# A change to a kernel

A Trainium2 kernel in raw Bass. Each change is traced through the code before it is run; then its result is given, and at the end why.

## The inputs

The reference program's inputs, by name, type and shape:

~~~text
x: float32 [2, 512, 128]
cond_1024: float32 [2, 128]
itok_BxSx2_0_63: int32 [2, 512, 2]
mask_BxS_bk0: bool [2, 512]
L0_cond_W_ada: float32 [128, 768]
L0_cond_b_ada: float32 [768]
L0_cond_Wq: float32 [128, 128]
L0_cond_bq: float32 [128]
L0_cond_Wk: float32 [128, 128]
L0_cond_bk: float32 [128]
L0_cond_Wv: float32 [128, 128]
L0_cond_bv: float32 [128]
L0_cond_Wo: float32 [128, 128]
L0_cond_bo: float32 [128]
L0_cond_W1: float32 [128, 512]
L0_cond_b1: float32 [512]
L0_cond_W2: float32 [512, 128]
L0_cond_b2: float32 [128]
L1_cond_qkv_w: float32 [128, 384]
L1_cond_qkv_b: float32 [384]
L1_cond_proj_w: float32 [128, 128]
L1_cond_proj_b: float32 [128]
L1_cond_fc1_w: float32 [128, 512]
L1_cond_fc1_b: float32 [512]
L1_cond_fc2_w: float32 [512, 128]
L1_cond_fc2_b: float32 [128]
L1_cond_ada_w: float32 [128, 768]
L1_cond_ada_b: float32 [768]
L2_cond_w_scale: float32 [128, 128]
L2_cond_w_offset: float32 [128, 128]
L2_cond_wq: float32 [128, 128]
L2_cond_wk: float32 [128, 128]
L2_cond_wv: float32 [128, 128]
L2_cond_wo: float32 [128, 128]
L2_cond_mlp_ln_scale: float32 [128]
L2_cond_w1: float32 [128, 512]
L2_cond_w2: float32 [512, 128]
L3_cond_ada_w: float32 [128, 384]
L3_cond_ada_b: float32 [384]
L3_cond_ssm_w1: float32 [128, 128]
L3_cond_ssm_b1: float32 [128]
L3_cond_ssm_w2: float32 [128, 128]
L3_cond_ssm_b2: float32 [128]
L3_cond_bwd_w1: float32 [128, 128]
L3_cond_bwd_b1: float32 [128]
L3_cond_bwd_w2: float32 [128, 128]
L3_cond_bwd_b2: float32 [128]
L3_cond_ffada_w: float32 [128, 384]
L3_cond_ffada_b: float32 [384]
L3_cond_ff_w1: float32 [128, 256]
L3_cond_ff_b1: float32 [256]
L3_cond_ff_w2: float32 [256, 128]
L3_cond_ff_b2: float32 [128]
~~~

## The kernel

This version passes the check below. Parts that the changes do not touch are left out, as marked.

~~~python
from contextlib import ExitStack
import numpy as np
import concourse.bass as bass
from concourse import mybir
F32 = mybir.dt.float32
BF16 = mybir.dt.bfloat16
I32 = mybir.dt.int32
U8 = mybir.dt.uint8
ALU = mybir.AluOpType
ACT = mybir.ActivationFunctionType
AX_X = mybir.AxisListType.X
P = 128
NB, S, D, H, HD, FF = 2, 512, 128, 16, 8, 512
T = S // P
LAYERS = 3
CHAINS = LAYERS * NB
GROUPS = H // 4
SCORE_SCALE = [HD ** -0.5, HD ** -0.5, D ** -0.5]
EPS = [1e-5, 1e-6, 1e-5, 1e-6]
PARTS_Q = [0, 0, 0, 1, 1, 2]
PARTS_K = [0, 1, 2, 0, 1, 0]
MAX_ROW = 96
RING_P = 12
MOD = 14
V_BIAS, V_ONE, V_BQ, V_BK, V_BV, V_B1, V_LN2, V_SSM1, V_FF1, V_ZERO, V_N = 0, 14, [28, 31, 50], [29, 32, 50], [30, 33, 50], [34, 38, None], 42, 43, 45, 50, 51
W_Q, W_K, W_V, W_O, W_1, W_2 = 0, 128, 256, 384, 512, 1024
STRIDE = 17
LAG_B = 6
LAG_V = 1
def chain_of_job_layers(k):
    return k // NB, k % NB
def dense_items(k):
    layer = k // NB
    items = []
    if layer > 0:
        items += [("OT", 2), ("WO", 1), ("XH", 1), ("TR", 2), ("W1", 1), ("W2", 1)]
    if layer == LAYERS:
        items += [("XH", 1), ("TR", 2), ("MK", 1), ("W1S", 1), ("W2S", 1), ("XH", 1), ("TR", 2), ("W1F", 1), ("W2F", 1)]
        return items
    if layer == 0:
        items += [("ST", 1)]
    items += [("XH", 1), ("TR", 2), ("K", 1), ("Q", 1), ("V", 1)]
    if layer > 0:
        items += [("RK", 1), ("RQ", 1)]
    items += [("SQ", 1), ("DQK", 1)]
    return items
PLACES = (0, 2, 3)
def make_plan():
    last = STRIDE * (CHAINS - 1) + LAG_B + H + LAG_V + 1
    plan = [[[] for _ in PLACES] for _ in range(last + 60)]
    def put(at, item):
        plan[at // 3][at % 3].append(item)
        return at
    def put_job(k, at, items=None):
        for name, gap in items or dense_items(k):
            put(at, (name, k))
            at += gap
        return at
# ... lines 59 to 76 left out
def first_slot(q):
    return 1 + STRIDE * q
PLAN = make_plan()
SLOTS = len(PLAN)
def maxima_of(s):
    for q in range(CHAINS):
        if 0 <= s - first_slot(q) < H:
            return q, s - first_slot(q)
    return None
def exps_of(s):
    for q in range(CHAINS):
        n = s - first_slot(q) - LAG_B
        if 0 <= n < H:
            return GROUPS * q + n // 4, n % 4
    return None
def max_rows_of(s):
    for q in range(CHAINS):
        n = s - first_slot(q)
        if n in (4, 8, 12, 16):
            return GROUPS * q + n // 4 - 1
    return None
def uses_of_dense_bank(name):
    if name in ("ADA0", "ADA1", "OG", "OT", "WO", "TR", "W2", "W2S", "W2F", "K", "Q", "V", "RK", "RQ", "ANG"):
        return 1
    return {"W1": 4, "W1S": 2, "W1F": 2}.get(name, 0)
def number_uses():
    dense, tiles, stats, xg, count = {}, {}, {}, {}, {}
    nd = nt = 0
    for s in range(SLOTS):
        for i in range(4):
            if maxima_of(s):
                tiles[("max", s, i)] = nt
                nt += 1
            if i == 2 and max_rows_of(s) is not None:
                tiles[("rows", s)] = nt
                nt += 1
# ... lines 113 to 118 left out
DENSE_USE, TILE_USE = number_uses()
def walk():
    seen = {}
    for s in range(SLOTS):
        for i in range(4):
            items = []
            if i in PLACES:
                for item in PLAN[s][PLACES.index(i)]:
                    n = seen.get(item, 0)
                    seen[item] = n + 1
                    items.append((item[0], item[1], n))
            yield s, i, items
# ... lines 131 to 149 left out
NORM_NO, GATED_NO = norm_order()
GATE_OF = {("WO", 1): (0, 0), ("W2", 1): (0, 1), ("WO", 2): (1, 0), ("W2", 2): (1, 1), ("W2S", 3): (2, 0), ("W2F", 3): (2, 1)}
def next_gated(name, k):
    layer = k // NB
    if name == "WO" and layer in (1, 2):
        return "W2", k
    if name == "W2" and layer == 1:
        return "WO", k + 2
    if name == "W2" and layer == 3:
        return "W2S", k
    if name == "W2S":
        return "W2F", k
    return None
def build(nc, ins, y):
    ctx = ExitStack()
    with ctx:
        def sb(name, shape, dt=F32):
            return ctx.enter_context(nc.sbuf_tensor(name, shape, dt))
        def sem(name):
            return ctx.enter_context(nc.semaphore(name))
        x = sb("x", [P, NB, T, D])
        xg = sb("xg", [P, NB, T, D])
        q_stack = sb("q_stack", [P, NB, H, S], BF16)
        k_stack = sb("k_stack", [P, NB, H, S], BF16)
        v_ones = sb("v_ones", [P, NB, T, H, 32])
        probs = sb("probs", [P, RING_P, S])
# ... lines 176 to 184 left out
        pos_i = sb("pos_i", [2, NB, S], I32)
        pos_f = sb("pos_f", [2, NB, S])
        rot1 = sb("rot1", [P, NB, 2, S])
        rot2 = sb("rot2", [P, 2, S])
        mask_words = sb("mask_words", [P, NB, S // 4], I32)
        mask_row = mask_words[:, :, :].bitcast(U8)
        mask_col_words = sb("mask_col_words", [P, NB * T // 4], I32)
        mask_u8 = mask_col_words[:, :].bitcast(U8).rearrange("p (b t) -> p b t", b=NB)
        mask_col = sb("mask_col", [P, NB, T])
        cond = sb("cond", [P, NB])
        silu = sb("silu", [P, 4, NB])
        xhat = sb("xhat", [P, 2, T, D])
        hT = sb("hT", [P, 2, S])
        work = sb("work", [P, 6, S])
        hid = work[:, 0:4]
        parts = sb("parts", [P, 2, 3, S], BF16)
        oT_raw = sb("oT_raw", [P, S])
        o_tok = sb("o_tok", [P, T, D])
        oT = sb("oT", [P, S])
        rden = sb("rden", [P, T, 4])
        gated = work[:, 5].rearrange("p (t d) -> p t d", t=T)
        bst = sb("bst", [P, T, 6])
        mv = sb("mv", [P, 2, T, 2])
        rstd = sb("rstd", [P, 2, T])
        half = sb("half", [P, 5])
        mx = sb("mx", [P, 2, T, 4])
        mres = sb("mres", [P, 2, T, 4])
        mparts = sb("mparts", [P, 2, T, 3, 4], BF16)
        mrows = sb("mrows", [12, 2, S], BF16)
        ang, turns = work[:, 2], work[:, 3]
        pflat = probs[:, :, :].rearrange("p a b -> p (a b)")
        ada = pflat[:, 0:2560]
        rows = pflat[:, 2560:2560 + 13 * D]
        cwide = pflat[:, 4608:4608 + 4 * P].rearrange("p (a n) -> p a n", a=4)
        max_ps = ctx.enter_context(nc.psum_tensor("max_ps", [P, 2, S], F32))
        exp_ps = ctx.enter_context(nc.psum_tensor("exp_ps", [P, 3, S], F32))
        pv_ps = ctx.enter_context(nc.psum_tensor("pv_ps", [P, S], F32))
        dense_ps = ctx.enter_context(nc.psum_tensor("dense_ps", [P, 2, S], F32))
        x_in = [sem(f"x{b}_in") for b in range(NB)]
        small_in, ada0_in, ada1_in, rows_in = sem("small_in"), sem("ada0_in"), sem("ada1_in"), sem("rows_in")
        w_in = [sem(f"w{n}_in") for n in range(LAYERS + 1)]
        late_in = sem("late_in")
        stack_zero = [sem(f"stack_zero{b}") for b in range(NB)]
        v_set = [sem(f"v_set{b}") for b in range(NB)]
        zeros_set, ones_set = sem("zeros_set"), sem("ones_set")
        stacked = [sem(f"stacked{b}") for b in range(NB)]
        tile_full, tile_free = sem("tile_full"), sem("tile_free")
        max_split = sem("max_split")
        rows_in_stack = [sem(f"rows_in_stack{n}") for n in range(2)]
        shifted, exp_done, quad_done, quad_out = sem("shifted"), sem("exp_done"), sem("quad_done"), sem("quad_out")
        v_ready, o_ready = sem("v_ready"), sem("o_ready")
        dense_full = sem("dense_full")
        res_read, ang_read = sem("res_read"), sem("ang_read")
        cond_ready, silu_exp, mod_ready = sem("cond_ready"), sem("silu_exp"), sem("mod_ready")
        gates_full, gates_ready, gate_b_ready = sem("gates_full"), sem("gates_ready"), sem("gate_b_ready")
        id_ready, pos_ready, ang_ready, sincos = sem("id_ready"), sem("pos_ready"), sem("ang_ready"), sem("sincos")
        stats_ready, rstd_ready, xhat_ready, h_ready, h_masked = sem("stats_ready"), sem("rstd_ready"), sem("xhat_ready"), sem("h_ready"), sem("h_masked")
        qk_ready, cos_done, roped, split_k, split_q = sem("qk_ready"), sem("cos_done"), sem("roped"), sem("split_k"), sem("split_q")
        oT_ready, hid_ready, xg_ready, y_ready, y_out = sem("oT_ready"), sem("hid_ready"), sem("xg_ready"), sem("y_ready"), sem("y_out")
        dve_step, pool_step = sem("dve_step"), sem("pool_step")
        def use(item):
            return DENSE_USE[item]
        def bank(n):
            return dense_ps[:, n % 2, :]
        def h_item(k, c):
            return NORM_NO[(k, c)]
        MLP = {"W1": (4, 0), "W1S": (2, 1), "W1F": (2, 2)}
        def mlp_weights(name, layer):
            if name in ("W1", "W2"):
                t = w[layer - 1]
                return t[:, W_1:W_1 + FF], t[:, W_2:W_2 + FF]
            t = w[LAYERS]
            return (t[:, 0:256], t[:, 256:512]) if name in ("W1S", "W2S") else (t[:, 512:768], t[:, 768:1024])
        def norm_of(name, k):
            layer = k // NB
            if layer == 0:
                return NORM_NO[(k, 0)]
            if name == "W1":
                return NORM_NO[(k, 0)]
            if name == "W1F":
                return NORM_NO[(k, 2)]
            return NORM_NO[(k, 1)]
# ... lines 267 to 275 left out
                n = DENSE_USE[(name, k, c)]
                if name in ("WO", "W2", "W2S", "W2F"):
                    residuals += 1
                    residual_no[(name, k)] = residuals
                for j in range(uses_of_dense_bank(name)):
                    read_of[n + j] = {
                        "ADA0": (mod_ready, 1), "ADA1": (mod_ready, 2), "V": (v_ready, k + 1),
                        "TR": (h_ready, NORM_NO.get((k, c), 0) + 1), "K": (qk_ready, 2 * k + 1), "Q": (qk_ready, 2 * k + 2),
                        "OT": (oT_ready, k - NB + 1), "OG": (o_ready, k + 1), "ANG": (ang_read, k + 1),
                        "RK": (roped, 2 * (k - NB) + 1), "RQ": (roped, 2 * (k - NB) + 2),
                    }.get(name) or ((hid_ready, hid_no[(name, k)] - MLP[name][0] + j + 1) if name in MLP else (res_read, residuals))
        block = ctx.enter_context(nc.Block())
        @block.sync
        def _(sp):
            sp.dma_start(x[:, 0], ins["x"][0].rearrange("(t p) d -> p t d", p=P)).then_inc(x_in[0], 16)
            sp.dma_start(cond[:, :], ins["cond"]).then_inc(small_in, 16)
            sp.dma_start(vec[:, :], ins["vec"]).then_inc(small_in, 16)
            sp.dma_start(ident[:, :], ins["ident"]).then_inc(small_in, 16)
            sp.dma_start(ada[:, 0:768], ins["ada"][:, 0:768]).then_inc(ada0_in, 16)
            sp.dma_start(w[0][:, 0:512], ins["w0"][:, 0:512]).then_inc(w_in[0], 16)
            sp.dma_start(x[:, 1], ins["x"][1].rearrange("(t p) d -> p t d", p=P)).then_inc(x_in[1], 16)
            sp.dma_start(ada[:, 768:2560], ins["ada"][:, 768:2560]).then_inc(ada1_in, 16)
            sp.dma_start(rows, ins["rows"].to_broadcast([P, 13 * D])).then_inc(rows_in, 16)
            def stack(k, which, target, of_part, split_done):
                layer, b = chain_of_job_layers(k)
                sp.wait_ge(split_done, k + 1)
                for r, part in enumerate(of_part):
                    sp.dma_start(target[8 * r:8 * r + 8, b], parts[:, which, part, :]).then_inc(stacked[b], 16)
            for s, i, items in walk():
                if i == 3 and max_rows_of(s) is not None:
                    G = max_rows_of(s)
                    b = (G // GROUPS) % NB
                    sp.wait_ge(tile_free, TILE_USE[("rows", s)] + 1)
                    for part in range(3):
                        sp.dma_start(q_stack[MAX_ROW + part:MAX_ROW + part + 1, b, 4 * (G % GROUPS):4 * (G % GROUPS) + 4, :],
                                     mrows[4 * part:4 * part + 4, G % 2, :]).then_inc(rows_in_stack[G % 2], 16)
                for name, k, c in items:
                    if name == "DQK":
                        if k < NB:
                            sp.wait_ge(stack_zero[k], 2)
                        stack(k, 0, k_stack, PARTS_K, split_k)
                        stack(k, 1, q_stack, PARTS_Q, split_q)
                        if k == 0:
                            sp.dma_start(w[0][:, 512:1536], ins["w0"][:, 512:1536]).then_inc(w_in[0], 16)
                            sp.dma_start(turn[:, :, :], ins["turn"]).then_inc(late_in, 16)
                            sp.dma_start(freq[:, :], ins["freq"]).then_inc(late_in, 16)
                            sp.dma_start(pos_i[:, :, :], ins["pos"]).then_inc(late_in, 16)
                            sp.dma_start(rot2[:, :, :], ins["rot2"]).then_inc(late_in, 16)
                            for b in range(NB):
                                sp.dma_start(mask_words[:, b, :], ins["mask_row"][b:b + 1, :].to_broadcast([P, S // 4])).then_inc(late_in, 16)
                            sp.dma_start(mask_col_words[:, :], ins["mask_col"]).then_inc(late_in, 16)
                            for n in range(1, LAYERS + 1):
                                sp.dma_start(w[n][:, :], ins[f"w{n}"]).then_inc(w_in[n], 16)
            for b in range(NB):
                sp.wait_ge(y_ready, b + 1)
                sp.dma_start(y[b].rearrange("(t p) d -> p t d", p=P), x[:, b]).then_inc(y_out, 16)
            sp.wait_ge(y_out, 16 * NB)
        LATE = 16 * 7
        @block.tensor
        def _(pe):
            def take(n):
                if n >= 2:
                    pe.wait_ge(*read_of[n - 2])
            def turn_tiles(n, src):
                for t in range(T):
                    mm = pe.transpose(bank(n)[:, t * P:(t + 1) * P], src(t), ident[:, :])
                mm.then_inc(dense_full, 1)
            def token_product(n, lhs, weights):
                for t in range(T):
                    mm = pe.matmul(bank(n)[:, t * D:(t + 1) * D], lhs[:, t * P:(t + 1) * P], weights, start=True, stop=True)
                mm.then_inc(dense_full, 1)
# ... lines 347 to 420 left out
                        pe.wait_ge(h_ready, i + 1)
                    if name == "W1":
                        pe.wait_ge(w_in[layer - 1], 32 if layer == 1 else 16)
                    else:
                        pe.wait_ge(w_in[LAYERS], 16)
                    w1, _ = mlp_weights(name, layer)
                    for j in range(chunks):
                        take(n + j)
                        pe.matmul(bank(n + j), w1[:, j * P:(j + 1) * P], hT[:, i % 2, :], start=True, stop=True).then_inc(dense_full, 1)
                elif name in ("W2", "W2S", "W2F"):
                    first = name.replace("2", "1")
                    chunks = MLP[first][0]
                    _, w2 = mlp_weights(name, layer)
                    pe.wait_ge(hid_ready, hid_no[(first, k)])
                    take(n)
                    for t in range(T):
                        for j in range(chunks):
                            mm = pe.matmul(bank(n)[:, t * D:(t + 1) * D], hid[:, j, t * P:(t + 1) * P], w2[:, j * D:(j + 1) * D],
                                           start=(j == 0), stop=(j == chunks - 1))
                    mm.then_inc(dense_full, 1)
            for s, i, items in walk():
                if exps_of(s):
                    G, kt = exps_of(s)
                    q, g = G // GROUPS, G % GROUPS
                    b, h, n = q % NB, 4 * g + i, 16 * G + 4 * kt + i
                    if kt == 0 and i == 0:
                        pe.wait_ge(rows_in_stack[G % 2], 48 * (G // 2 + 1))
                        if G == 0:
                            pe.wait_ge(ones_set, 2)
                            pe.wait_ge(gates_ready, 1)
                    if n >= 3:
                        pe.wait_ge(exp_done, n - 2)
                    pe.matmul(exp_ps[:, n % 3, :], k_stack[:, b, h, kt * P:(kt + 1) * P], q_stack[:, b, h, :],
                              start=True, stop=True).then_inc(shifted, 1)
                if maxima_of(s):
                    q, h = maxima_of(s)
                    b, n = q % NB, TILE_USE[("max", s, i)]
                    if h == 0 and i == 0:
                        pe.wait_ge(stacked[b], 192 * (q // NB + 1))
                    if n >= 2:
                        pe.wait_ge(tile_free, n - 1)
                    pe.matmul(max_ps[:, n % 2, :], q_stack[0:MAX_ROW, b, h, i * P:(i + 1) * P], k_stack[0:MAX_ROW, b, h, :],
                              start=True, stop=True).then_inc(tile_full, 1)
                if i == 1 and exps_of(s - LAG_V):
                    G, kt = exps_of(s - LAG_V)
                    q, g = G // GROUPS, G % GROUPS
                    b = q % NB
                    pe.wait_ge(exp_done, 16 * G + 4 * kt + 4)
                    if kt == 0:
                        pe.wait_ge(v_ready, q + 1)
                        if G > 0:
                            pe.wait_ge(quad_out, G)
                    for j in range(4):
                        n = 16 * G + 4 * kt + j
                        mm = pe.matmul(pv_ps[32 * j:32 * j + 32, :], v_ones[:, b, kt, 4 * g + j, :], probs[:, n % RING_P, :],
                                       start=(kt == 0), stop=(kt == T - 1))
                    mm.then_inc(quad_done, 1)
                if i == 2 and max_rows_of(s) is not None:
                    G = max_rows_of(s)
                    n = TILE_USE[("rows", s)]
                    pe.wait_ge(max_split, G + 1)
                    pe.wait_ge(tile_free, n - 1)
                    out = max_ps[:, n % 2, :].bitcast(BF16)
                    for t in range(T):
                        mm = pe.transpose(out[0:12, t * P:(t + 1) * P], mparts[:, G % 2, t].rearrange("p a b -> p (a b)"), ident_bf[:, :])
                    mm.then_inc(tile_full, 1)
                for item in items:
                    dense(item)
        @block.scalar
        def _(act):
            def dense(item):
                name, k, c = item
                layer, b = chain_of_job_layers(k)
                n = use(item)
                if name == "ADA0":
                    act.wait_ge(small_in, 48)
                    act.activation(silu[:, 0, :], cond[:, :], ACT.Exp, scale=-1.0).then_inc(silu_exp, 1)
                elif name == "TR":
                    i = NORM_NO[(k, c)]
                    if layer == 0:
                        act.wait_ge(mod_ready, 1)
                        sh, sc = modv[:, 0, b:b + 1], modv[:, 1, b:b + 1]
                    else:
                        act.wait_ge(mod_ready, 2)
                        cols = {(1, 0): 2, (1, 1): 4, (2, 0): 6, (2, 1): 8, (3, 1): 10, (3, 2): 12}.get((layer, c))
                        if cols is None:
                            sh, sc = vec[:, V_ZERO:V_ZERO + 1], vec[:, V_LN2:V_LN2 + 1]
                        else:
                            sh, sc = modv[:, cols, b:b + 1], modv[:, cols + 1, b:b + 1]
                    act.wait_ge(dense_full, n + 1)
                    act.activation(hT[:, i % 2, :], bank(n), ACT.Identity, bias=sh, scale=sc).then_inc(h_ready, 1)
                elif name in ("K", "Q"):
                    col = (V_BK if name == "K" else V_BQ)[layer]
                    act.wait_ge(dense_full, n + 1)
                    act.activation(work[:, 0 if name == "K" else 1, :], bank(n), ACT.Identity, bias=vec[:, col:col + 1]).then_inc(qk_ready, 1)
                elif name == "OT":
                    col = V_BV[layer - 1]
                    act.wait_ge(dense_full, n + 1)
                    act.activation(oT[:, :], bank(n), ACT.Identity, bias=vec[:, col:col + 1]).then_inc(oT_ready, 1)
                elif name in MLP:
                    chunks = MLP[name][0]
                    if name == "W1":
                        col = V_B1[layer - 1]
                    else:
                        col = V_SSM1 if name == "W1S" else V_FF1
                    f = ACT.Gelu if name == "W1S" or (name == "W1" and layer == 1) else ACT.Gelu_apprx_tanh
                    for j in range(chunks):
                        bias = vec[:, V_ZERO:V_ZERO + 1] if col is None else vec[:, col + j:col + j + 1]
                        act.wait_ge(dense_full, n + j + 1)
                        act.activation(hid[:, j, :], bank(n + j), f, bias=bias).then_inc(hid_ready, 1)
                elif name == "SIN":
                    act.wait_ge(ang_ready, 4)
                    act.activation(rot1[:, :, :, :], rot1[:, :, :, :], ACT.Sin).then_inc(sincos, 1)
            act.wait_ge(zeros_set, 1)
            for t in (k_stack, q_stack):
                act.activation(t[:, 1].rearrange("p h s -> p (h s)").bitcast(F32), half[:, 4:5].to_broadcast([P, H * S // 2]), ACT.Copy).then_inc(stack_zero[1], 1)
            act.activation(v_ones[:, 1].rearrange("p t h e -> p (t h e)"), half[:, 4:5].to_broadcast([P, T * H * 32]), ACT.Copy).then_inc(v_set[1], 1)
            for s, i, items in walk():
                if exps_of(s):
# ... lines 540 to 548 left out
                if i == 2 and exps_of(s - LAG_V) and exps_of(s - LAG_V)[1] == T - 1:
                    G = exps_of(s - LAG_V)[0]
# ... lines 551 to 557 left out
        def _(dve):
            steps = [0]
            def settle(ins):
                steps[0] += 1
                ins.then_inc(dve_step, 1)
                dve.wait_ge(dve_step, steps[0])
            def statistics(b, i):
                for t in range(T):
                    ins = dve.bn_stats(bst[:, t, :], x[:, b, t, :])
                settle(ins)
                for t in range(T):
                    ins = dve.bn_aggr(mv[:, i % 2, t, :], bst[:, t, :])
                ins.then_inc(stats_ready, 1)
            def split(src, res, which, done_sem):
                settle(dve.tensor_copy(parts[:, which, 0, :], src))
                settle(dve.tensor_tensor(res, src, parts[:, which, 0, :], ALU.subtract))
                settle(dve.tensor_copy(parts[:, which, 1, :], res))
                dve.tensor_tensor(parts[:, which, 2, :], res, parts[:, which, 1, :], ALU.subtract).then_inc(done_sem, 1)
            def dense(item):
# ... lines 577 to 579 left out
                if name == "ADA0":
                    dve.wait_ge(dense_full, n + 1)
                    settle(dve.tensor_tensor(modv[:, 0:4, :], bank(n)[:, 0:8].rearrange("p (m b) -> p m b", b=NB),
                                             vec[:, V_BIAS:V_BIAS + 4].unsqueeze(2).to_broadcast([P, 4, NB]), ALU.add))
                    dve.tensor_tensor(modv[:, 0:4, :], modv[:, 0:4, :],
                                      vec[:, V_ONE:V_ONE + 4].unsqueeze(2).to_broadcast([P, 4, NB]), ALU.add).then_inc(mod_ready, 1)
                    dve.wait_ge(silu_exp, 1)
                    settle(dve.tensor_scalar(silu[:, 1, :], silu[:, 0, :], 1.0, None, ALU.add))
# ... lines 588 to 590 left out
                    dve.wait_ge(cond_ready, 2)
                    dve.tensor_copy(cwide[:, 0:2, :], cond[:, :].unsqueeze(2).to_broadcast([P, NB, P]))
                    dve.tensor_copy(cwide[:, 2:4, :], silu[:, 3, :].unsqueeze(2).to_broadcast([P, NB, P])).then_inc(cond_ready, 1)
                elif name == "ADA1":
                    dve.wait_ge(dense_full, n + 1)
                    settle(dve.tensor_tensor(modv[:, 4:14, :], bank(n)[:, 0:20].rearrange("p (m b) -> p m b", b=NB),
                                             vec[:, V_BIAS + 4:V_BIAS + 14].unsqueeze(2).to_broadcast([P, 10, NB]), ALU.add))
                    dve.tensor_tensor(modv[:, 4:14, :], modv[:, 4:14, :],
                                      vec[:, V_ONE + 4:V_ONE + 14].unsqueeze(2).to_broadcast([P, 10, NB]), ALU.add).then_inc(mod_ready, 1)
                elif name == "GATE":
                    dve.wait_ge(gates_full, 1)
                    dve.wait_ge(rows_in, 16)
                    for r in range(3):
                        ins = dve.tensor_tensor(gate[:, r].rearrange("p g b d -> p g b d"),
                                                exp_ps[:, r, :].rearrange("p (g b d) -> p g b d", g=2, b=NB),
                                                rows[:, 2 * r * D:2 * (r + 1) * D].rearrange("p (g d) -> p g d", g=2).unsqueeze(2).to_broadcast([P, 2, NB, D]),
                                                ALU.add)
                    ins.then_inc(gates_ready, 1)
# ... lines 609 to 618 left out
                elif name == "MK":
                    i = NORM_NO[(k, 1)]
                    dve.wait_ge(late_in, LATE)
                    dve.wait_ge(h_ready, i + 1)
                    if b == 0:
                        settle(dve.tensor_copy(mask_col[:, :, :], mask_u8))
                    dve.tensor_tensor(hT[:, i % 2, :], hT[:, i % 2, :], mask_row[:, b, :], ALU.mult).then_inc(h_masked, 1)
                elif name == "V":
                    if k < NB:
                        dve.wait_ge(v_set[k], 2)
                    dve.wait_ge(dense_full, n + 1)
                    dve.tensor_copy(v_ones[:, b, :, :, 0:HD], bank(n).rearrange("p (t h d) -> p t h d", t=T, d=HD)).then_inc(v_ready, 1)
                elif name in ("RK", "RQ"):
                    m = 0 if name == "RK" else 1
                    r = 2 * (k - NB) + m
                    sin = rot1[:, b, 0, :] if layer == 1 else rot2[:, 0, :]
                    dve.wait_ge(dense_full, n + 1)
                    if k == NB:
                        dve.wait_ge(sincos, 1)
                    settle(dve.tensor_tensor(work[:, 4 + m, :], bank(n), sin, ALU.mult))
                    dve.wait_ge(cos_done, r + 1)
                    dve.tensor_tensor(work[:, m, :], work[:, 2 + m, :], work[:, 4 + m, :], ALU.add).then_inc(roped, 1)
                elif name == "SQ":
                    if layer == 0:
                        dve.wait_ge(qk_ready, 2 * k + 2)
                    else:
                        dve.wait_ge(roped, 2 * (k - NB) + 2)
                    if k > 0:
                        dve.wait_ge(stacked[(k - 1) % 2], 192 * ((k - 1) // 2 + 1))
                    split(work[:, 1, :], work[:, 5, :], 1, split_q)
                elif name == "ANG":
                    dve.wait_ge(dense_full, n + 1)
                    dve.tensor_copy(ang[:, :], bank(n)).then_inc(ang_read, 1)
                    dve.wait_ge(ang_read, k + 1)
                elif name == "RED":
                    bb, f = k // 2, k % 2
                    out = rot1[:, bb, f, :]
                    magic = 12582912.0
                    two_pi_hi = 6.28125
                    two_pi_lo = float(2 * np.pi - 6.28125)
                    pi = 3.1415925
                    settle(dve.tensor_scalar(turns[:, :], ang[:, :], float(1 / (2 * np.pi)), 0.25 * f, ALU.mult, ALU.add))
                    settle(dve.tensor_scalar(turns[:, :], turns[:, :], magic, magic, ALU.add, ALU.subtract))
                    settle(dve.scalar_tensor_tensor(out=out, in0=turns[:, :], scalar=-two_pi_hi, in1=ang[:, :], op0=ALU.mult, op1=ALU.add))
                    settle(dve.scalar_tensor_tensor(out=out, in0=turns[:, :], scalar=-two_pi_lo, in1=out, op0=ALU.mult, op1=ALU.add))
                    settle(dve.tensor_scalar(out, out, float(np.pi / 2) * f, pi, ALU.add, ALU.min))
                    ins = dve.tensor_scalar(out, out, -pi, None, ALU.max)
                    ins.then_inc(ang_ready, 1)
                    dve.wait_ge(ang_ready, k + 1)
                elif name == "OG":
                    g = k % GROUPS
                    src = bank(n).rearrange("p (t j e) -> p t j e", t=T, j=4)
                    dve.wait_ge(dense_full, n + 1)
                    if k > 0:
                        dve.wait_ge(o_ready, k)
                    settle(dve.reciprocal(rden[:, :, :], src[:, :, :, HD]))
                    dve.tensor_tensor(o_tok[:, :, 32 * g:32 * g + 32].rearrange("p t (j d) -> p t j d", d=HD), src[:, :, :, 0:HD],
                                      rden[:, :, :].unsqueeze(3).to_broadcast([P, T, 4, HD]), ALU.mult).then_inc(o_ready, 1)
                elif name in ("WO", "W2", "W2S", "W2F"):
                    src = bank(n).rearrange("p (t d) -> p t d", t=T)
                    dve.wait_ge(dense_full, n + 1)
                    if (name, k) in GATED_NO:
                        r, gi = GATE_OF[(name, layer)]
                        g_tile = gate[:, r, gi, b, :].unsqueeze(1).to_broadcast([P, T, D])
                        dve.tensor_tensor(gated[:, :, :], src, g_tile, ALU.mult).then_inc(res_read, 1)
                        dve.wait_ge(res_read, residual_no[(name, k)])
                        dve.wait_ge(xg_ready, GATED_NO[(name, k)] + 1)
                        if name == "W2S":
                            for t in range(T):
                                ins = dve.scalar_tensor_tensor(out=x[:, b, t, :], in0=gated[:, t, :], scalar=mask_col[:, b, t:t + 1],
                                                               in1=xg[:, b, t, :], op0=ALU.mult, op1=ALU.add)
                        else:
                            ins = dve.tensor_tensor(x[:, b], gated[:, :, :], xg[:, b], ALU.add)
                        if name == "W2F":
                            ins.then_inc(y_ready, 1)
                        else:
                            settle(ins)
                    else:
                        dve.tensor_tensor(x[:, b], src, x[:, b], ALU.add).then_inc(res_read, 1)
                        dve.wait_ge(res_read, residual_no[(name, k)])
                    if name != "W2F":
                        nxt = {"WO": 0, "W2": 1, "W2S": 2}[name]
                        statistics(b, NORM_NO[(k, nxt)])
            zero32 = q_stack[:, 0].rearrange("p h s -> p (h s)").bitcast(F32)
            dve.memset(half[:, 4:5], 0.0).then_inc(zeros_set, 1)
            dve.memset(half[:, 0:T], -0.5).then_inc(id_ready, 1)
            dve.memset(zero32, 0.0).then_inc(stack_zero[0], 1)
            dve.memset(v_ones[:, 0], 0.0).then_inc(v_set[0], 1)
            dve.wait_ge(v_set[0], 1)
            dve.memset(v_ones[:, 0, :, :, HD:HD + 1], 1.0).then_inc(v_set[0], 1)
            for s, i, items in walk():
                if i == 0 and max_rows_of(s) is not None:
                    G = max_rows_of(s)
                    m, r, pt = mx[:, G % 2], mres[:, G % 2], mparts[:, G % 2]
                    dve.wait_ge(tile_free, TILE_USE[("max", s - 1, 3)] + 1)
                    settle(dve.tensor_scalar(pt[:, :, 0, :], m, -1.0, None, ALU.mult))
                    settle(dve.tensor_tensor(r, m, pt[:, :, 0, :], ALU.add))
                    settle(dve.tensor_scalar(pt[:, :, 1, :], r, -1.0, None, ALU.mult))
                    settle(dve.tensor_tensor(r, r, pt[:, :, 1, :], ALU.add))
                    dve.tensor_scalar(pt[:, :, 2, :], r, -1.0, None, ALU.mult).then_inc(max_split, 1)
                if maxima_of(s):
                    q, h = maxima_of(s)
                    G, n = GROUPS * q + h // 4, TILE_USE[("max", s, i)]
                    dve.wait_ge(tile_full, n + 1)
                    dve.tensor_reduce(mx[:, G % 2, i, h % 4:h % 4 + 1], max_ps[:, n % 2, :], AX_X, ALU.max).then_inc(tile_free, 1)
                if i == 2 and max_rows_of(s) is not None:
                    G = max_rows_of(s)
                    n = TILE_USE[("rows", s)]
                    dve.wait_ge(tile_full, n + 1)
                    if G >= 2:
                        dve.wait_ge(rows_in_stack[G % 2], 48 * (G // 2))
                    dve.tensor_copy(mrows[:, G % 2, :], max_ps[0:12, n % 2, :].bitcast(BF16)[:, 0:S]).then_inc(tile_free, 1)
                for item in items:
                    dense(item)
        @block.gpsimd
        def _(pool):
            steps = [0]
            def settle(ins):
                steps[0] += 1
                ins.then_inc(pool_step, 1)
                pool.wait_ge(pool_step, steps[0])
            def inv_std(i, eps):
                pool.wait_ge(stats_ready, i + 1)
                settle(pool.tensor_scalar(rstd[:, i % 2, :], mv[:, i % 2, :, 1], eps, None, ALU.add))
                pool.tensor_tensor(rstd[:, i % 2, :], rstd[:, i % 2, :], half[:, 0:T], ALU.pow).then_inc(rstd_ready, 1)
            def add_bias(step, k):
                layer, b = chain_of_job_layers(k)
                r, gi = GATE_OF[(step, layer)]
                gb = gate_b[:, r, gi, b, :]
                if step == "W2S":
                    for t in range(T):
                        pool.wait_ge(h_masked, b + 1)
                        ins = pool.tensor_scalar(xg[:, b, t, :], gb, mask_col[:, b, t:t + 1], 1.0, ALU.mult, ALU.mult)
                    settle(ins)
                    pool.tensor_tensor(xg[:, b], xg[:, b], x[:, b], ALU.add).then_inc(xg_ready, 1)
                else:
                    pool.tensor_tensor(xg[:, b], x[:, b], gb.unsqueeze(1).to_broadcast([P, T, D]), ALU.add).then_inc(xg_ready, 1)
            def split(src, res, which, done_sem):
                settle(pool.tensor_scalar(parts[:, which, 0, :], src, 1.0, 1.0, ALU.mult, ALU.mult))
                settle(pool.tensor_tensor(res, src, parts[:, which, 0, :], ALU.subtract))
                settle(pool.tensor_scalar(parts[:, which, 1, :], res, 1.0, 1.0, ALU.mult, ALU.mult))
                pool.tensor_tensor(parts[:, which, 2, :], res, parts[:, which, 1, :], ALU.subtract).then_inc(done_sem, 1)
            def dense(item):
                name, k, c = item
                layer, b = chain_of_job_layers(k)
                if name == "ST":
                    if k == 0:
                        pool.wait_ge(id_ready, 1)
                    inv_std(k, EPS[0])
                elif name == "GATE":
                    pool.wait_ge(gates_ready, 1)
                    settle(pool.tensor_tensor(rows[:, 10 * D:11 * D], rows[:, 10 * D:11 * D], rows[:, 11 * D:12 * D], ALU.add))
                    for r in range(3):
                        for gi in range(2):
                            col = (6 + 2 * r + gi) if (r, gi) != (2, 1) else 12
                            ins = pool.tensor_tensor(gate_b[:, r, gi], gate[:, r, gi],
                                                     rows[:, col * D:(col + 1) * D].unsqueeze(1).to_broadcast([P, NB, D]), ALU.mult)
                    ins.then_inc(gate_b_ready, 1)
                elif name == "XG0":
                    pool.wait_ge(gate_b_ready, 1)
                    for bb in range(NB):
                        pool.wait_ge(x_in[bb], 16)
                    add_bias("WO", 2)
                    add_bias("WO", 3)
                    pool.wait_ge(late_in, LATE)
                    pool.tensor_copy(pos_f[:, :, :], pos_i[:, :, :]).then_inc(pos_ready, 1)
                elif name in ("K", "Q") and layer > 0:
                    m = 0 if name == "K" else 1
                    cos = rot1[:, b, 1, :] if layer == 1 else rot2[:, 1, :]
                    if k == NB and m == 0:
                        pool.wait_ge(sincos, 1)
                        pool.wait_ge(late_in, LATE)
                    pool.wait_ge(qk_ready, 2 * k + 1 + m)
                    pool.tensor_tensor(work[:, 2 + m, :], work[:, m, :], cos, ALU.mult).then_inc(cos_done, 1)
                elif name == "RK" or (name == "K" and layer == 0):
                    if layer == 0:
                        pool.wait_ge(qk_ready, 2 * k + 1)
                    else:
                        pool.wait_ge(roped, 2 * (k - NB) + 1)
                    if k > 0:
                        pool.wait_ge(stacked[(k - 1) % 2], 192 * ((k - 1) // 2 + 1))
                    split(work[:, 0, :], work[:, 4, :], 0, split_k)
                elif name in ("WO", "W2", "W2S"):
                    i = NORM_NO[(k, {"WO": 0, "W2": 1, "W2S": 2}[name])]
                    inv_std(i, EPS[layer - 1] if name == "WO" else EPS[layer])
                    nxt = next_gated(name, k)
                    if nxt:
                        add_bias(*nxt)
            flat = [k_stack[:, b].rearrange("p h s -> p (h s)").bitcast(F32) for b in range(NB)]
            one_pair = float(np.array([0x3F803F80], np.uint32).view(np.float32)[0])
            pool.memset(flat[0], 0.0).then_inc(stack_zero[0], 1)
            for s, i, items in walk():
                for item in items:
                    dense(item)
                    if item[0] == "ST" and item[1] == 1:
                        pool.wait_ge(v_set[1], 1)
                        pool.memset(v_ones[:, 1, :, :, HD:HD + 1], 1.0).then_inc(v_set[1], 1)
                        pool.wait_ge(v_set[1], 2)
                        for b in range(NB):
                            pool.wait_ge(stack_zero[b], 2)
                            pool.memset(flat[b][MAX_ROW:MAX_ROW + 3], one_pair).then_inc(ones_set, 1)
                            pool.wait_ge(ones_set, b + 1)
def lay_out(a):
    f = np.float32
    def vecs(*cols):
        return [np.asarray(c, f).reshape(-1, P) for c in cols]
    def heads_inner(m):
        return m.reshape(m.shape[:-1] + (H, HD)).swapaxes(-1, -2).reshape(m.shape)
    def layer(wq, wk, wv, wo, w1, w2):
        return np.concatenate([heads_inner(wq), heads_inner(wk), wv, wo, w1, rows_by_tile(w2)], 1)
    def rows_by_tile(m):
        return m.reshape(-1, P, m.shape[1]).transpose(1, 0, 2).reshape(P, -1)
    b0, b1, b3, b3f = a["L0_cond_b_ada"], a["L1_cond_ada_b"], a["L3_cond_ada_b"], a["L3_cond_ffada_b"]
    zero, one = np.zeros(P, f), np.ones(P, f)
    qkv_w, qkv_b = a["L1_cond_qkv_w"], a["L1_cond_qkv_b"]
    shift_scale = [b[c * D:(c + 1) * D] for b, cs in ((b0, (0, 1, 3, 4)), (b1, (0, 1, 3, 4))) for c in cs]
    shift_scale += [zero, zero] + [b[c * D:(c + 1) * D] for b in (b3, b3f) for c in (0, 1)]
    ones = [one if m % 2 == 1 and m != 9 else zero for m in range(MOD)]
    vec = vecs(*shift_scale, *ones,
               heads_inner(a["L0_cond_bq"]), heads_inner(a["L0_cond_bk"]), a["L0_cond_bv"],
               heads_inner(qkv_b[0:D]), heads_inner(qkv_b[D:2 * D]), qkv_b[2 * D:],
               a["L0_cond_b1"], a["L1_cond_fc1_b"], a["L2_cond_mlp_ln_scale"], a["L3_cond_ssm_b1"], a["L3_cond_bwd_b1"],
               a["L3_cond_ff_b1"])
    vec = np.concatenate(vec, 0)
    pad = np.zeros((V_N - len(vec), P), f)
    vec = np.concatenate([vec, pad], 0).T
    ada = np.concatenate([a["L0_cond_W_ada"], a["L1_cond_ada_w"], a["L2_cond_w_offset"], a["L2_cond_w_scale"],
                          a["L3_cond_ada_w"], a["L3_cond_ffada_w"]], 1)
    gates = [b0[2 * D:3 * D], b0[5 * D:], b1[2 * D:3 * D], b1[5 * D:], b3[2 * D:], b3f[2 * D:]]
    rows = np.concatenate(gates + [a["L0_cond_bo"], a["L0_cond_b2"], a["L1_cond_proj_b"], a["L1_cond_fc2_b"],
                                   a["L3_cond_ssm_b2"], a["L3_cond_bwd_b2"], a["L3_cond_ff_b2"]])[None, :]
    turn = np.zeros((P, 2, P), f)
    freq = np.zeros((2, P), f)
    inv1 = (f(1.0) / f(100.0) ** (np.arange(0, 4, 2, dtype=f) / f(4))).astype(f)
    inv2 = (f(10000.0) ** (-np.arange(0, HD, 2, dtype=f) / f(HD))).astype(f)
    grid = np.arange(S, dtype=f)[:, None] * inv2[None, :]
    rot2 = np.zeros((P, 2, S), f)
    for d in range(HD):
        for h in range(H):
            to = d * H + h
            turn[(d + 2 if d % 4 < 2 else d - 2) * H + h, 0, to] = -1 if d % 4 < 2 else 1
            turn[(d + 1 if d % 2 == 0 else d - 1) * H + h, 1, to] = -1 if d % 2 == 0 else 1
            freq[d // 4, to] = inv1[d % 2]
            rot2[to, 0], rot2[to, 1] = np.sin(grid[:, d // 2].astype(np.float64)), np.cos(grid[:, d // 2].astype(np.float64))
    mask = a["mask_BxS_bk0"].view(np.uint8)
    return {
        "x": a["x"], "cond": a["cond_1024"].T, "vec": vec, "ident": np.eye(P, dtype=f), "ada": ada, "rows": rows,
        "turn": turn, "freq": freq, "rot2": rot2,
        "pos": a["itok_BxSx2_0_63"].transpose(2, 0, 1), "mask_row": mask.view(np.int32),
        "mask_col": np.ascontiguousarray(mask.reshape(NB, T, P).transpose(2, 0, 1)).reshape(P, NB * T).view(np.int32),
        "w0": layer(*[a["L0_cond_" + n] for n in ("Wq", "Wk", "Wv", "Wo", "W1", "W2")]),
        "w1": layer(qkv_w[:, 0:D], qkv_w[:, D:2 * D], qkv_w[:, 2 * D:], a["L1_cond_proj_w"], a["L1_cond_fc1_w"], a["L1_cond_fc2_w"]),
        "w2": layer(*[a["L2_cond_" + n] for n in ("wq", "wk", "wv", "wo", "w1", "w2")]),
        "w3": np.concatenate([a["L3_cond_ssm_w1"], a["L3_cond_bwd_w1"], a["L3_cond_ssm_w2"], a["L3_cond_bwd_w2"],
                              a["L3_cond_ff_w1"], rows_by_tile(a["L3_cond_ff_w2"])], 1),
    }
def kernel(**inputs):
# ... lines 876 to 879 left out
    for name, a in lay_out({n: np.asarray(v) for n, v in inputs.items()}).items():
        a = np.ascontiguousarray(a)
        arrays[f"in_{name}_dram"] = a
        ins[name] = nc.dram_tensor(f"in_{name}_dram", a.shape, mybir.dt.from_np(a.dtype), kind="ExternalInput").ap()
    y = nc.dram_tensor("out_0_dram", (NB, S, D), F32, kind="ExternalOutput").ap()
# ... lines 885 to 888 left out
~~~

## The check

Each version is built for the chip and then run in the instruction-level simulator with its race detector on. The run must end, and the outputs must be finite and agree with the reference within bounds. A version can fail by a data race, a semaphore race, a deadlock, NaN or inf, wrong values, a read of memory that it has not written, or a refusal by the build. The simulator fills memory that was never written with NaN and refuses most reads of bytes that still belong to an earlier tile.

## Change 1, to the kernel above

~~~diff
--- before.py
+++ after.py
@@ -19,6 +19,8 @@
 EPS = [1e-5, 1e-6, 1e-5, 1e-6]
 PARTS_Q = [0, 0, 0, 1, 1, 2]
 PARTS_K = [0, 1, 2, 0, 1, 0]
+STACK_DMAS = len(PARTS_Q) + len(PARTS_K) + 1
+ZERO_ROW = 8 * len(PARTS_K)
 MAX_ROW = 96
 RING_P = 12
 MOD = 14
@@ -301,6 +303,8 @@
                 sp.wait_ge(split_done, k + 1)
                 for r, part in enumerate(of_part):
                     sp.dma_start(target[8 * r:8 * r + 8, b], parts[:, which, part, :]).then_inc(stacked[b], 16)
+                if target is q_stack:
+                    sp.dma_start(q_stack[MAX_ROW:MAX_ROW + 3, b], k_stack[ZERO_ROW:ZERO_ROW + 3, b]).then_inc(stacked[b], 16)
             for s, i, items in walk():
                 if i == 3 and max_rows_of(s) is not None:
                     G = max_rows_of(s)
@@ -456,10 +460,10 @@
                     q, h = maxima_of(s)
                     b, n = q % NB, TILE_USE[("max", s, i)]
                     if h == 0 and i == 0:
-                        pe.wait_ge(stacked[b], 192 * (q // NB + 1))
+                        pe.wait_ge(stacked[b], 16 * STACK_DMAS * (q // NB + 1))
                     if n >= 2:
                         pe.wait_ge(tile_free, n - 1)
-                    pe.matmul(max_ps[:, n % 2, :], q_stack[0:MAX_ROW, b, h, i * P:(i + 1) * P], k_stack[0:MAX_ROW, b, h, :],
+                    pe.matmul(max_ps[:, n % 2, :], q_stack[:, b, h, i * P:(i + 1) * P], k_stack[:, b, h, :],
                               start=True, stop=True).then_inc(tile_full, 1)
                 if i == 1 and exps_of(s - LAG_V):
                     G, kt = exps_of(s - LAG_V)
@@ -644,7 +648,7 @@
                     else:
                         dve.wait_ge(roped, 2 * (k - NB) + 2)
                     if k > 0:
-                        dve.wait_ge(stacked[(k - 1) % 2], 192 * ((k - 1) // 2 + 1))
+                        dve.wait_ge(stacked[(k - 1) % 2], 16 * STACK_DMAS * ((k - 1) // 2 + 1))
                     split(work[:, 1, :], work[:, 5, :], 1, split_q)
                 elif name == "ANG":
                     dve.wait_ge(dense_full, n + 1)
@@ -796,7 +800,7 @@
                     else:
                         pool.wait_ge(roped, 2 * (k - NB) + 1)
                     if k > 0:
-                        pool.wait_ge(stacked[(k - 1) % 2], 192 * ((k - 1) // 2 + 1))
+                        pool.wait_ge(stacked[(k - 1) % 2], 16 * STACK_DMAS * ((k - 1) // 2 + 1))
                     split(work[:, 0, :], work[:, 4, :], 0, split_k)
                 elif name in ("WO", "W2", "W2S"):
                     i = NORM_NO[(k, {"WO": 0, "W2": 1, "W2S": 2}[name])]
~~~

### Trace

1. Hunks in order.
 - Constants: `STACK_DMAS` = 6 + 6 + 1 = 13, `ZERO_ROW` = 8·6 = 48.
 - `stack`: one more SP DMA per job, k_stack rows 48–50 into q_stack rows 96–98 of batch b, raising `stacked[b]` by 16.
 - PE maximum: the wait goes from 192 to 208 per job, and both operands grow from partitions 0–95 to 0–127.
 - DVE `SQ` and Pool `RK`/`K`: the same new count.

2. Do the counts agree? The k call issues 6 DMAs and the q call 7, since `target is q_stack` holds only there. That is 13·16 = 208. Job 0 leaves `stacked[0]` at 208, job 2 at 416, job 4 at 624; jobs 1, 3, 5 do the same on `stacked[1]`. PE at q=0 waits for 208, at q=2 for 416, at q=5 for 624. `SQ` at k=1 waits for `stacked[0]` at 208, and at k=5 for `stacked[0]` at 16·13·3 = 624. All three printed waits are at full multiples. Job k+2's DMAs wait for its splits, which follow the wait on job k+1, so no early increment fills a count. Counts hold.

3. Is the new DMA legal, with a written source? Both sides are [3, 16, 512] bf16, partition dim first, contiguous rows. Source rows 48–50 lie past the six 8-row parts (0–47) and below the ones (96–98). They are zeroed: batch 0 by `pool.memset(flat[0], 0.0)`, batch 1 by ACT Copies, q_stack batch 0 by DVE. `sp.wait_ge(stack_zero[k], 2)` precedes both `stack` calls for k<2. Nothing later writes rows 48–50, so the source stays zero.

4. Can the zeroing DMA clobber live max rows? Chain 0's exponents run in slots 7–22 and read q_stack rows 96–98 there. Job 2 writes the same batch only after `split_q` reaches 3. That needs job 2's Q, whose input passes through chain 0's attention output, made from every exponent of that chain. Rows 96–98 are thus drained by data dependence, although the middle links (`OT`, `WO` on PE) are partly left out.

5. Do max rows arrive before a maximum reads zeros? Group 0 of chain 0 is written at slot 5, i=3, into heads 0–3. Maxima of heads 0–3 ran in slots 1–4, and the row tile comes after their `tile_free`. Group 3 (slot 17) writes heads 12–15 after slots 13–16. Different heads are disjoint bytes. In value, q rows 96–98 are 0 for a maximum, so the product with 1 or 0 in k adds nothing; rows 99–127 are zero on both sides. The scores come out unchanged and finite.

6. Who writes k_stack rows 96–98, now read by each maximum? `pool.memset(flat[b][MAX_ROW:MAX_ROW + 3], one_pair).then_inc(ones_set, 1)`, run after item ("ST", 1) on Pool. PE waits for it only in the exponent branch: `if G == 0: pe.wait_ge(ones_set, 2)`, first reached in slot 7. The first maximum is in slot 1, i=0, behind `stacked[0]` ≥ 208 alone. Before the change it stopped at row 95 and never touched these bytes.

7. Does some other path order them? `stacked[0]` rests on `split_k` ≥ 1, from Pool's ("K", 0), and `split_q`, from DVE. If ("ST", 1) stood ahead of ("K", 0) on Pool, `pool.wait_ge(ones_set, b + 1)` would hold the split back and close the gap. If it stands after, the memset runs beside SP's DMAs and PE's maxima. `make_plan`'s placing of jobs 0 and 1 is left out, so this order is not printed.

8. What do printed lines say about it? PE's slot 1, i=0 maximum blocks on job 0's K and Q, so job 0's dense items must sit before it, in slot 0. Chain 1 starts only at slot 18, and its ("ST", 1) needs only to precede slot 7 on Pool. Batch 1's x is queued behind batch 0's x, `ada` and w0, so job 1's statistics come later. Putting ("ST", 1) ahead of ("K", 0) would hold chain 0's critical split behind that load. The likelier order is after, which leaves nothing between the memset and PE's reads in slots 1–6. The two could also differ in time without a wait, which a race detector still counts as unordered.

9. Weighing: counts, zero source, row reuse and values close. The one open access is the maximum's read of k_stack rows 96–98 against Pool's ones memset, which `ones_set` guards only from slot 7 on. Its outcome would be harmless numerically, so the forecast is a data race, resting on the unseen place of ("ST", 1); if that item comes first, the version passes.

Verdict before the run: it fails with a data race (chance of passing: 29 in 100).

### Result

The version failed with a data race.

~~~text
RaceCondition: Single-core race (core 0)
WRITE(k_stack) without proper synchronization with prior op READ(k_stack) which is PE instruction #40, but this WRITE is only synchronized with PE instructions through #37.
Prior Instruction I-324 :  PE Matmult wait:S[tile_free]>=2 out=[dt.float32@max_ps_set+512:[[1024, 128], [1, 512]]] in=[dt.bfloat16@k_stack_set:[[16384, 128], [1, 512]], dt.bfloat16@q_stack_set+384:[[16384, 128], [1, 128]]] start_tensor_calc=True stop_tensor_calc=True tile_size=(128, 128) tile_position=(0, 0)  update:S[tile_full]++1
Current Instruction I-6308 :  PL Memset wait:S[stack_zero0]>=2 out=[dt.float32@k_stack_set+786432:[[8192, 3], [1, 4096]]] mode=Const constant=1065369472  update:S[ones_set]++1
~~~

## Trying a fix

Steps 6 to 8 found it: I-6308 is the batch 0 `one_pair` memset (786432 = 96·8192), I-324 the h=0, i=3 maximum (n=3, `tile_free` 2). PE needs `ones_set` before its first maximum, and the memsets must precede Pool's walk, lest that wait likely deadlock.

~~~diff
--- before.py
+++ after.py
@@ -462,4 +462,6 @@
                     if h == 0 and i == 0:
                         pe.wait_ge(stacked[b], 16 * STACK_DMAS * (q // NB + 1))
+                        if q == 0:
+                            pe.wait_ge(ones_set, 2)
                     if n >= 2:
                         pe.wait_ge(tile_free, n - 1)
@@ -812,4 +814,8 @@
             one_pair = float(np.array([0x3F803F80], np.uint32).view(np.float32)[0])
             pool.memset(flat[0], 0.0).then_inc(stack_zero[0], 1)
+            for b in range(NB):
+                pool.wait_ge(stack_zero[b], 2)
+                pool.memset(flat[b][MAX_ROW:MAX_ROW + 3], one_pair).then_inc(ones_set, 1)
+                pool.wait_ge(ones_set, b + 1)
             for s, i, items in walk():
                 for item in items:
@@ -819,8 +825,4 @@
                         pool.memset(v_ones[:, 1, :, :, HD:HD + 1], 1.0).then_inc(v_set[1], 1)
                         pool.wait_ge(v_set[1], 2)
-                        for b in range(NB):
-                            pool.wait_ge(stack_zero[b], 2)
-                            pool.memset(flat[b][MAX_ROW:MAX_ROW + 3], one_pair).then_inc(ones_set, 1)
-                            pool.wait_ge(ones_set, b + 1)
 def lay_out(a):
     f = np.float32
~~~

Both `ones_set` increments now precede every maximum, so each read of k_stack rows 96–98 follows its write. The hoisted memsets wait only for `stack_zero`, raised by opening writes of Pool, DVE and ACT that need no walk item, so no cycle forms. The total of `ones_set` stays 2. The remaining risk is a second race, on q_stack rows 96–98, but `tile_free`, `stacked` and the data path through `split_q` order those writes. Chance of passing: 90 in 100.

The patched version passed the check.

The run confirms that the order closes the race; the patched version was not run on a chip. It cures the fault. Pool's walk now starts after the ACT Copies. "Must precede Pool's walk" is too strong: a place in the walk ahead of ("K", 0) would do, since the first maximum needs that split anyway. The deadlock at the old place is more than likely: by the message the old memset comes after PE #37, and the first maximum, at #37 or earlier, would wait for that memset. The data path through `split_q` runs partly over left-out lines. "Wait only for `stack_zero`" omits `pool.wait_ge(ones_set, b + 1)`.

## Why change 1 failed

The rule is the message's: a write needs an order against an earlier read of the same bytes, whatever the values. In the passing kernel the bound `k_stack[0:MAX_ROW, ...]` kept the maxima off the rows of ones. By the code, a chip would likely get the same scores: k holds zero or one there, while the q rows 96–98 are zero for every maximum. Not run on a chip.

The trace in hindsight. The forecast was right, and by the real cause: step 6 decided it. A clause of step 8 was too strong: it leaves nothing between the memset and the reads of slots 1–6, but the message orders the memset after PE #37, and with the slot 1, i = 3 maximum at #40 the i = 0 maximum is at #37 or earlier, so that first read is ordered. Step 8 is also loose on the loads: only `ada[:, 0:768]` and `w[0][:, 0:512]`, not all of `ada` and w0, are issued ahead of batch 1's x. The recounts hold: 13·16 = 208, 416 and 624, exponents in slots 7–22, row tiles in slots 5 and 17. Steps 7 and 8 rested on the left-out lines of `make_plan`. The result settles their doubt: the batch 0 memset is not ordered with the slot 1, i = 3 maximum, so ("ST", 1) does not stand ahead of ("K", 0) on Pool. The trace named no second fault, and the patched version showed none.

To carry over. When an operand is widened over more partitions, list every writer of the added rows and check that each write is ordered, by a chain of waits or, on one engine, an explicit drain, against every widened read, not only against the older reader; multiplying those rows by zero does not satisfy the race detector.
